# A change to a kernel

A Trainium2 kernel in raw Bass. Each change is traced through the code before it is run; then its result is given, and at the end why.

## The inputs

From the reference program:

~~~python
kernel_name = 'mk_prb_d2_jaxref_r8_4e878e'
~~~

The reference program's inputs, by name, type and shape:

~~~text
L0_attn_x: float32 [16, 512, 128]
L0_attn_W_DQ: float32 [64, 8]
L0_attn_W_UQ: float32 [8, 64]
L0_attn_W_DKV: float32 [128, 8]
L0_attn_W_UKV: float32 [16, 128]
L0_attn_W_QR: float32 [64, 8]
L0_attn_W_KR: float32 [64, 8]
L0_attn_W_O: float32 [8, 8]
L0_attn_q_norm_w: float32 [8]
L0_attn_k_norm_w: float32 [8]
L0_ffn_W_r: float32 [128, 128]
L0_ffn_W_k: float32 [128, 128]
L0_ffn_W_v: float32 [128, 128]
L0_ffn_mu_r: float32 [128]
L0_ffn_mu_k: float32 [128]
L1_attn_w_qkv: float32 [128, 384]
L1_attn_w_proj: float32 [128, 128]
L1_attn_b_proj: float32 [128]
L1_ffn_fc1_A: float32 [32, 128, 64]
L1_ffn_fc1_B: float32 [32, 64, 512]
L1_ffn_fc2_A: float32 [32, 512, 64]
L1_ffn_fc2_B: float32 [32, 64, 128]
L1_ffn_fc1_logits: float32 [32]
L1_ffn_fc2_logits: float32 [32]
~~~

## The kernel

This version passes the check below. Parts that the changes do not touch are left out, as marked.

~~~python
import collections
import math
from contextlib import ExitStack
from itertools import zip_longest
import numpy as np
import concourse.bass as bass
from concourse import mybir
F32 = mybir.dt.float32
BF16 = mybir.dt.bfloat16
I32 = mybir.dt.int32
U16 = mybir.dt.uint16
ALU = mybir.AluOpType
ACT = mybir.ActivationFunctionType
AX_X = mybir.AxisListType.X
P = 128
NB, T, D = 16, 512, 128
H, HD = 16, 8
NT = T // P
G = 4
NG = H // G
FF = 512
NF = FF // P
PRIM, RANK = 32, 64
NC = PRIM * RANK // P
VW = 32
SCALE = float(HD) ** -0.5
LN_EPS = 1e-5
RMS_EPS = 1.1920929e-07
NEG = -1e30
TWO_ONES = 1.0 + 0x3F80 / 2.0 ** 23
PHI = (1.0 + math.sqrt(5.0)) / 2.0
GELU_C, GELU_K = 0.7978845608028654, 0.044715
Q_PARTS = (0, 0, 1, 0, 1, 2)
K_PARTS = (0, 1, 0, 2, 1, 0)
TERMS = len(Q_PARTS)
BROW = 48
BIAS_ROWS = 4 * 3
MROW = BROW + BIAS_ROWS
KROWS = MROW + 2
E, HALF = 2, P // 2
STACK_DMAS = 2 * E * TERMS
MROW_DMAS = 2
FIRST, LAST = -2, NB
COMPOSE_FROM = 24
ST_BANKS, MAX_BANKS = 2, 4
PACKS = {
    0: (((0, 0),), ((2, 0), (2, 2)), ((0, 1),), ((1, 0), (3, 0)), ((0, 2),), ((1, 1), (3, 1)), ((0, 3),),
        ((2, 1), (2, 3)), ((1, 2), (3, 2)), ((1, 3), (3, 3))),
    1: tuple(((kt, j),) for kt in range(NT) for j in (1, 0, 3, 2)),
}
TILES = [[(p, pack, tile) for p, pack in enumerate(PACKS[layer]) for tile in pack] for layer in range(2)]
PACK_ROWS = len(PACKS[0])
EXPS = [len(PACKS[layer]) for layer in range(2)]
def beside_tiles(layer):
    seen, order = collections.Counter(), []
    for _, _, (kt, j) in TILES[layer]:
        e, qt = 1 - j % E, NT - 1 - kt
        order.append((e + E * seen[e, qt], qt))
        seen[e, qt] += 1
    return order
BESIDE = [beside_tiles(layer) for layer in range(2)]
def max_blocks(i):
    _, pack, tile = TILES[0][i]
    qt = BESIDE[0][i][1]
    if qt == 1:
        column, diagonal = 2 * P * pack.index(tile), (P, 3 * P)
    elif qt == NT - 1:
        column, diagonal = 0, (3 * P,)
    else:
        column, diagonal = (0 if qt == 2 else 3 * P), (2 * P, 3 * P)
    return column, (diagonal if tile == pack[-1] else None)
def max_column(j, qt):
    return 2 * NT * (j % E) + NT * (j // E) + qt
def place(layer, kt, j):
    if layer == 1:
        return G * kt + j, 0, T
    width = T - P * kt
    row, column = {0: (j, 0), 1: (G + j, 0), 3: (G + j, T - P), 2: (2 * G + j % 2, 2 * P * (j // 2))}[kt]
    return row, column, width
WORK_USES = {
    0: {"OT0": (1, 0, -1), "MT0": (4, 0, 0), "FR": (6, 1, 1), "FK": (8, 0, 1), "FV": (13, 0, 1),
# ... lines 82 to 89 left out
OTHER_WORK = {
    0: {"MIX": (0, 1), "LN": (4, 2), "NORM": (7, 2), "VALUES": (15, 1), "POST": (21, -1), "STORE": (22, -1),
        "SQUARE": (32, 2), "MEAN": (34, 2), "ROOT": (38, 2), "SCALE_QK": (43, 2)},
    1: {"LN": (4, 2), "NORM": (16, 2), "BESIDE": (22, -1), "STORE": (32, -1)},
}
USES = [sorted(((n, use[2]) for n, use in WORK_USES[layer].items()), key=lambda n: WORK_USES[layer][n[0]][0])
        for layer in range(2)]
def bf16_parts(x):
    parts, left = [], np.asarray(x, np.float64)
    for _ in range(3):
        bits = left.astype(np.float32).view(np.uint32)
        bits = ((bits + 0x7FFF + ((bits >> 16) & 1)) >> 16).astype(np.uint32)
        parts.append(bits.astype(np.uint16))
        left = left - (bits << 16).view(np.float32).astype(np.float64)
    return parts
def position_tables():
# ... lines 106 to 111 left out
    def sign_bits(x):
        return np.where(x > 0, 0x3F80, np.where(x < 0, 0xBF80, 0)).astype(np.uint16)
    q_rows, k_rows = np.zeros((BIAS_ROWS, T), np.uint16), np.zeros((BIAS_ROWS, T), np.uint16)
    for n, (query, key) in enumerate(((p, f1), (g * p, f2))):
        q_rows[3 * n:3 * n + 3], k_rows[3 * n:3 * n + 3] = bf16_parts(query), sign_bits(key)
    for n, (query, key) in enumerate(((g * g, -f1 * p), (g, -f2 * p)), start=2):
        q_rows[3 * n:3 * n + 3], k_rows[3 * n:3 * n + 3] = sign_bits(query), bf16_parts(key)
    near = np.exp(-np.abs(pos[:, None] - pos[None, :])) + np.float32(1e-8)
    near = near.astype(np.float64) / np.exp((f1 + f2 * g)[None, :] * (p[:, None] - p[None, :]) * SCALE)
    near = np.stack([near[P * b:P * b + P, P * b:P * b + P].T for b in range(NT)], axis=1)
    return order, q_rows, k_rows, near.astype(np.float32)
class Body:
    def __init__(self, layer, number, i=None):
        self.layer, self.number, self.i = layer, number, i
        self.beside = None
    def has(self, off):
        return 0 <= self.number + off < NB
    def parity(self, off):
        return (self.number + off) % 2
    def due(self, name, slot):
        at = {**WORK_USES[self.layer], **OTHER_WORK[self.layer]}[name]
        return at[0] == slot and self.has(at[-1])
    def out(self, name, slot, more=0):
        at, later, off = WORK_USES[self.layer][name]
        return at + later + more == slot and self.has(off)
    def after(self, name, slot, later):
        at, off = OTHER_WORK[self.layer][name]
        return at + later == slot and self.has(off)
    def count(self, per, extra=0, off=0):
        fixed = per * (self.number + off) + extra
        return fixed if self.i is None else self.i * (2 * per) + fixed
    def packs(self, layer, u, number, off=0):
        return EXPS[layer] * (NG * (self.number + off) + u) + number
    def use(self, name):
        table = USES[self.layer]
        before = sum(1 for n in range(FIRST, self.number) for _, off in table if 0 <= n + off < NB)
        for n, off in table:
            if n == name:
                break
            before += self.has(off)
        return before if self.i is None else self.i * (2 * len(table)) + before
    def other_layers_uses(self, name):
        other = self.beside
        slot = WORK_USES[self.layer][name][0] + (other.layer == 0)
        table = USES[other.layer]
        before = sum(1 for n in range(FIRST, other.number) for _, off in table if 0 <= n + off < NB)
        return before + sum(1 for n, off in table if WORK_USES[other.layer][n][0] < slot and other.has(off))
def run(body):
    for _ in body:
        pass
def run_first_layer(eng, body):
    for n in range(FIRST + 2, LAST - 1):
        run(body(Body(0, n)))
def run_both_layers(body, n):
    old, new = Body(0, LAST - 1 + n), Body(1, FIRST + n)
    old.beside, new.beside = new, old
    for _ in zip_longest(body(old), body(new)):
        pass
def run_second_layer(eng, body):
    for n in range(FIRST + 2, LAST + 1):
        run(body(Body(1, n)))
def wait(eng, sem, value):
    if not isinstance(value, int) or value > 0:
        eng.wait_ge(sem, value)
def wait_apart(eng, sem, value, passed):
    if not isinstance(value, int):
        eng.wait_ge(sem, value)
        eng.sem_inc(passed, 1)
    elif value > 0:
        eng.wait_ge(sem, value)
def build(nc, a, out):
    x_in = a["L0_attn_x"]
    x1_dram = nc.dram_tensor("x1_between_layers", (NB, T, D), F32).ap()
    parts_dram = nc.dram_tensor("parts_scratch", (2, 3, P, T), BF16).ap()
# ... lines 186 to 193 left out
    with ExitStack() as ctx:
        def sb(name, shape, dt=F32):
            return ctx.enter_context(nc.sbuf_tensor(name, shape, dt))
        def sem(name):
            return ctx.enter_context(nc.semaphore(name))
        s1 = ctx.enter_context(nc.psum_tensor("scores_for_max", [P, MAX_BANKS, T], F32))
        st = ctx.enter_context(nc.psum_tensor("scores_transposed", [P, ST_BANKS, T], F32))
        acc = ctx.enter_context(nc.psum_tensor("pv_acc", [P, T], F32))
        work = ctx.enter_context(nc.psum_tensor("work", [P, T], F32))
        stacks = sb("stacks", [P, 2, 2, H // E * T], BF16)
# ... lines 204 to 211 left out
        x_tile = sb("x_tile", [P, NT, D])
        xn = sb("xn", [P, NT, D])
# ... lines 214 to 225 left out
        mv = sb("mv", [P, NT, 2])
        rstd = sb("rstd", [P, NT])
# ... lines 228 to 230 left out
        maxs = sb("maxs", [P, 2, G * NT])
        msp = sb("msp", [P, 2, G * NT], BF16)
# ... lines 233 to 267 left out
        setup_pool = sem("setup_pool")
# ... lines 269 to 271 left out
        S = []
        for layer in range(2):
# ... lines 274 to 284 left out
        ENGINES = 5
        SETUP_LOADS, LATER_LOADS = 18, 10
        def border(eng, n):
            eng.drain().then_inc(ready, 1)
            eng.wait_ge(ready, ENGINES * n)
# ... lines 290 to 293 left out
        def load_for_compose(eng, n):
            stage, name = compose_loads[n]
            eng.dma_start(stage.rearrange("p (c n) -> p c n", c=NC),
                          a[name].rearrange("(c p) n -> p c n", p=P)).then_inc(compose_in[n], 16)
        @block.sync
        def _(sp):
# ... lines 300 to 321 left out
            def body(B):
                s, layer = S[B.layer], B.layer
                def load_stack(side):
                    wait_apart(sp, s["parts_stored"], B.count(32, 32, 1), passed)
                    wait_apart(sp, s["st_ready"], B.count(NG * EXPS[layer], 0), passed)
                    dst = (qs, ks)[side][B.parity(1)]
                    for t, part in enumerate((Q_PARTS, K_PARTS)[side]):
                        heads = parts_dram[side, part].rearrange("(h e d) n -> e d h n", e=E, d=HD)
                        for e in range(E):
                            row = HALF * e + HD * t
                            sp.dma_start(dst[row:row + HD, :, :], heads[e]).then_inc(s["stack_loaded"], 16)
                def load_x(off):
                    wait_apart(sp, s["xn_done"], B.count(NT, 0, off), passed)
                    sp.dma_start(x_tile[:], x_src[layer][B.count(1, off)].rearrange("(t p) f -> p t f", p=P)
                                 ).then_inc(s["x_loaded"], 16)
                for u in range(NG):
                    if u == 0 and B.number == FIRST:
                        load_x(2)
                    off = (u + 1) // NG
                    nu = (u + 1) % NG
                    if B.has(off):
                        wait_apart(sp, s["work_taken"], B.use(f"MT{u}") + 1, passed)
                        for part in range(2):
                            sp.dma_start(
                                qs[B.parity(off)][MROW + part::HALF, G // E * nu:G // E * nu + G // E, :]
                                .rearrange("e j (x n) -> e (j x) n", n=P),
                                mT[2 * NT * E * part:2 * NT * E * (part + 1), :]).then_inc(s["mrow_loaded"], 16)
                    if u == 0 and B.has(-1):
                        if layer == 0:
                            wait(sp, s["post"], B.count(2, 0, -1))
                        elif B.has(-2):
                            sp.wait_ge(s["work_taken"], Body(1, B.number - 1).use("PR") + 1)
                        sp.dma_start(x_res[:], x_src[layer][B.count(1, -1)].rearrange("(t p) f -> p t f", p=P)
                                     ).then_inc(s["res_loaded"], 16)
                    if u < 2 and B.has(1) and (layer == 1 or u == 0):
                        load_stack(u)
                        if layer == 0:
                            load_stack(1)
                    if u == 2 and B.has(3):
                        load_x(3)
                    if u == 3 and B.has(2):
                        wait_apart(sp, s["stack_loaded"], B.count(16 * STACK_DMAS, 0, 2), passed)
                        for side in range(2):
                            wait_apart(sp, s["part2_done"], B.count(2, side + 1, 2), passed)
                            sp.dma_start(parts_dram[side].rearrange("a f n -> f a n"), parts[:, side]
                                         ).then_inc(s["parts_stored"], 16)
                    yield
# ... lines 369 to 377 left out
            run(first)
            sp.wait_ge(setup_pool, 5)
            run(body(Body(0, FIRST + 1)))
            run_first_layer(sp, body)
            old = S[0]
            sp.wait_ge(old["xn_done"], NT * NB)
            sp.wait_ge(old["x_stored"], 16 * NT * (LAST - 2))
            sp.wait_ge(old["stack_loaded"], 16 * STACK_DMAS * NB)
# ... lines 386 to 401 left out
        def _(pe):
# ... lines 403 to 414 left out
            def compose_first(slot):
                c = (slot - COMPOSE_FROM) // 2
                if slot < COMPOSE_FROM or slot % 2 or c >= NC:
                    return
                if c == 0:
                    pe.wait_ge(setup_dve, 6)
                    pe.wait_ge(compose_in[1], 16)
                last = mm(st[:, 0, :], stage_a1[:, P * c:P * c + P], stage_b1[:, FF * c:FF * c + FF],
                          start=(c == 0), stop=(c == NC - 1))
                if c == NC - 1:
                    last.then_inc(setup_pe, 1)
            def compose_second(slot):
                f, c = slot // NC, slot % NC
                if slot == 0:
                    pe.wait_ge(setup_dve, 7)
                    pe.wait_ge(compose_in[2], 16)
                last = mm(st[:, 1, P * f:P * f + P], stage_a2[:, FF * c + P * f:FF * c + P * f + P],
                          stage_b2[:, P * c:P * c + P], start=(c == 0), stop=(c == NC - 1))
                if slot == NF * NC - 1:
                    last.then_inc(setup_pe, 1)
            def body(B):
                s, layer = S[B.layer], B.layer
                def claim(name):
                    wait(pe, s["work_taken"], B.use(name))
                    if B.beside:
                        wait(pe, S[B.beside.layer]["work_taken"], B.other_layers_uses(name))
                def taken_out(name):
                    pe.wait_ge(s["work_taken"], B.use(name) + 1)
                def pv(off, pu, kt):
# ... lines 444 to 447 left out
                    if kt == 0:
                        wait(pe, s["acc_taken"], B.count(NG, pu, off))
                        if pu == 0 and layer == 0:
                            pe.wait_ge(s["vals_done"], B.count(1, 1, off))
# ... lines 452 to 459 left out
                def scores_t(u, i):
# ... lines 461 to 463 left out
                    if (kt, j) == pack[0]:
                        wait(pe, s["exp_done"], B.packs(layer, u, number) - ST_BANKS + 1)
                    q0 = P * kt if layer == 0 else 0
                    column = place(layer, kt, j)[1]
# ... lines 468 to 471 left out
                    if (kt, j) == pack[-1]:
                        last.then_inc(s["st_ready"], 1)
                def scores_max(off, su, i):
                    if su == 0 and i == 0:
                        pe.wait_ge(s["stack_loaded"], B.count(16 * STACK_DMAS, 16 * STACK_DMAS, off))
# ... lines 477 to 480 left out
                    if tile == pack[0]:
                        wait(pe, s["red_done"], before - MAX_BANKS + 1)
                    j, qt = BESIDE[layer][i]
                    bank, column = s1[:, before % MAX_BANKS, :], 0
# ... lines 485 to 507 left out
                def other(slot):
# ... lines 509 to 517 left out
                    if B.due(f"MT{u}", slot):
                        claim(f"MT{u}")
                        pe.wait_ge(s["msplit"], B.count(2 * NG, 2 * mu_ + 2, mo))
                        tr(work[0:2 * G * NT, 0:P // 2].bitcast(BF16), msp[:].rearrange("p a b -> p (a b)"),
                           identb[:]).then_inc(full, 1)
                    if B.due("XT", slot):
                        claim("XT")
                        pe.wait_ge(s["xn_done"], B.count(NT, NT, 2))
                        for t in range(NT):
                            last = tr(work[:, P * t:P * t + P], xn[:, t, :], ident[:])
# ... lines 528 to 625 left out
            run_both_layers(body, 0)
            pe.wait_ge(S[0]["red_done"], NG * EXPS[0] * NB)
            run_both_layers(body, 1)
            border(pe, 1)
# ... lines 630 to 632 left out
        def _(act):
# ... lines 634 to 640 left out
            def body(B):
                s, layer = S[B.layer], B.layer
                full, taken = s["work_full"], s["work_taken"]
                def filled(name):
                    act.wait_ge(full, B.use(name) + 1)
                def other(slot):
                    u = slot // 16
                    mo, mu_ = (u + 1) // NG, (u + 1) % NG
                    if B.out(f"MT{u}", slot):
                        filled(f"MT{u}")
                        wait(act, s["mrow_loaded"], B.count(NG * 16 * MROW_DMAS, 16 * MROW_DMAS * mu_, mo))
                        fn(mT[:], work[0:2 * G * NT, 0:P // 2].bitcast(BF16), ACT.Copy).then_inc(taken, 1)
                    if B.out("XT", slot):
# ... lines 654 to 660 left out
                    if layer == 0:
# ... lines 662 to 667 left out
                        for t in range(NT):
                            if B.out(f"PJ{t}", slot):
                                filled(f"PJ{t}")
                                if t == 0:
                                    wait(act, s["vals_done"], B.count(1, 0, 2))
                                fn(big[:, t, :], work[:], ACT.Copy).then_inc(taken, 1)
                        if B.due("VALUES", slot):
                            wait(act, s["pv_done"], B.count(NG * NT, 0))
                            fn(vals[:, B.parity(1), :, :, 0:HD],
                               big[:, :, 3 * P:4 * P].rearrange("p t (h d) -> p t h d", h=H), ACT.Copy
# ... lines 678 to 684 left out
                        if B.due("SQUARE", slot):
                            act.wait_ge(taken, B.use("PJ3") + 1)
                            fn(sqr[:], big[:, :, 0:2 * P], ACT.Square).then_inc(s["sq_done"], 1)
                        if B.due("ROOT", slot):
                            act.wait_ge(s["rms"], B.count(4, 3, 2))
                            fn(rrms[:], ssq[:], ACT.Sqrt).then_inc(s["root_done"], 1)
                    else:
                        for f in range(NF):
                            if B.out(f"H{f}", slot):
                                filled(f"H{f}")
                                wait(act, s["hidden_done"], B.count(NF, f, 1))
                                fn(fd[:], work[:], ACT.Copy)
                                fn(fa[:], work[:], ACT.Square, scale=GELU_K ** 0.5).then_inc(taken, 1)
# ... lines 698 to 703 left out
                        if B.out("VP", slot):
                            filled("VP")
                            wait(act, s["pv_done"], B.count(NG * NT, 0))
                            fn(vals[:, B.parity(1), :, :, 0:HD].rearrange("p t h d -> p (t h) d"),
                               work[:].rearrange("p (x d) -> p x d", d=HD), ACT.Copy).then_inc(taken, 1)
                        if B.out("Y", slot):
                            filled("Y")
                            if B.has(-1):
                                act.wait_ge(s["beside_done"], B.count(2, 2, -1))
                            fn(ffn[:, B.parity(1)].rearrange("p t d -> p (t d)"), work[:], ACT.Copy
                               ).then_inc(taken, 1)
                def first_part(side):
                    filled(("QT", "KT")[side])
                    wait(act, s["parts_stored"], B.count(32, 0, 2))
                    fn(parts[:, side, 0, :], work[:], ACT.Copy).then_inc(s["part0_done"], 1)
                def second_part(side):
                    act.wait_ge(taken, B.use(("QT", "KT")[side]) + 1)
                    fn(parts[:, side, 1, :], rest[:, side], ACT.Copy).then_inc(s["part1_done"], 1)
                for u in range(NG):
                    for kt in range(NT):
                        for j in range(G):
                            number, pack, tile = TILES[layer][4 * kt + j]
                            if B.has(0) and tile == pack[-1]:
                                if layer == 0 and number == 0:
                                    wait(act, s["pv_done"], B.count(NG * NT, NT * (u - 1)))
                                if layer == 1 and j == 0:
                                    wait(act, s["pv_done"], B.count(NG * NT, NT * (u - 1) + kt + 1))
                                act.wait_ge(s["st_ready"], B.count(NG * EXPS[layer], EXPS[layer] * u + number + 1))
                                row = place(layer, *tile)[0] + (PACK_ROWS * (u % 2) if layer == 0 else 0)
                                fn(probs[:, row, :], st[:, B.packs(layer, u, number) % ST_BANKS, :], ACT.Exp, scale=SCALE
                                   ).then_inc(s["exp_done"], 1)
                            eo, eu = (-1, NG - 1) if u == 0 else (0, u - 1)
                            if j == 1 and kt == NT - 1 and B.has(eo):
                                act.wait_ge(s["pv_done"], B.count(NG * NT, NT * eu + NT, eo))
                                if B.has(-1 if u < 2 else 0):
                                    filled(f"OT{u}")
                                fn(accS[:], acc[:], ACT.Copy).then_inc(s["acc_taken"], 1)
                            other(16 * u + 4 * kt + j)
                            yield
            run(body(Body(0, FIRST)))
            act.wait_ge(setup_pool, 5)
            run(body(Body(0, FIRST + 1)))
            act.wait_ge(stage_free, 3)
# ... lines 747 to 755 left out
        def _(dve):
            v = nc.vector
            def weigh(l):
                dve.wait_ge(compose_in[3 * l], 16)
                rows = (stage_a1, stage_b2)[l].rearrange("p (c n) -> p c n", c=NC)
                v.tensor_tensor(rows, rows, lcol[:, l, :].unsqueeze(2).broadcast_to([P, NC, P]),
                                ALU.mult).then_inc(setup_dve, 1)
            def set_up():
                dve.wait_ge(setup_in, 16 * SETUP_LOADS)
# ... lines 765 to 773 left out
                for l in range(2):
                    last = v.reduce_max(lst[:, l, 0:1], lall[:, l, :], AX_X)
                last.then_inc(rep_chain, 1)
                dve.wait_ge(rep_chain, 1)
                for l in range(2):
                    last = v.tensor_scalar(lst[:, l, 1:2], lst[:, l, 0:1], -1.0, None, ALU.mult)
                last.then_inc(setup_dve, 1)
                dve.wait_ge(setup_act, 2)
# ... lines 782 to 785 left out
                for l in range(2):
                    for two, rows in enumerate((slice(0, 64), slice(64, P))):
                        own = lall[rows, l, :].rearrange("p (c two) -> p two c", two=2)[:, two, :]
                        last = v.tensor_scalar(lcol[rows, l, :], own, lst[rows, l, 3:4], None, ALU.mult)
                last.then_inc(rep_chain, 1)
                dve.wait_ge(rep_chain, 3)
                dve.wait_ge(setup_pe, 2)
                v.tensor_tensor(wcat[:], s1[:, 0, :].rearrange("p (a n) -> p a n", a=4),
                                blocks[:].unsqueeze(1).broadcast_to([P, 4, P]), ALU.mult)
                v.tensor_tensor(normw[:, 1, :], normw[:, 0, :], normw[:, 1, :], ALU.mult).then_inc(rep_chain, 1)
                dve.wait_ge(rep_chain, 4)
                other_map = wcat[:, 2, :].rearrange("p (h d) -> p h d", h=H)
                v.tensor_tensor(other_map, other_map, normw[:, 0, :].unsqueeze(1).broadcast_to([P, H, HD]), ALU.mult)
                v.memset(xnT[:, :, 0:1], 0.0).then_inc(setup_dve, 1)
                weigh(0)
            def before_second_body():
                weigh(1)
                dve.wait_ge(later_in, 16 * LATER_LOADS)
                v.tensor_scalar(mu[:, 2:4], mu[:, 0:2], -1.0, 1.0, ALU.mult, ALU.add).then_inc(rep_chain, 1)
                dve.wait_ge(rep_chain, 5)
            def after_second_body():
                dve.wait_ge(setup_pe, 3)
                v.tensor_copy(w1[:], st[:, 0, :]).then_inc(stage_free, 1)
                dve.wait_ge(setup_pe, 4)
                v.tensor_scalar(w2[:].rearrange("p f d -> p (f d)"), st[:, 1, :], 0.5, None, ALU.mult
                                ).then_inc(stage_free, 1)
                v.memset(vals[:, 1], 0.0).then_inc(rep_chain, 1)
                dve.wait_ge(rep_chain, 6)
                v.memset(vals[:, 1, :, :, HD:HD + 1].rearrange("p t h d -> p (t h) d"), 1.0
                         ).then_inc(stage_free, 1)
            def body(B):
                s, layer = S[B.layer], B.layer
                full, taken = s["work_full"], s["work_taken"]
                def filled(name):
                    dve.wait_ge(full, B.use(name) + 1)
                def taken_out(name):
                    dve.wait_ge(taken, B.use(name) + 1)
                def link(op, name, per, n, off):
                    op.then_inc(s[name], 1)
                    dve.wait_ge(s[name], B.count(per, n, off))
                def first(u, kt):
                    mo, mu_ = (u + 1) // NG, (u + 1) % NG
                    if kt == 0 and B.has(mo):
                        m = maxs[:, mu_ % 2, :]
                        dve.wait_ge(s["red_done"], B.packs(layer, mu_ + 1, 0, mo))
                        link(v.tensor_scalar(msp[:, 0, :], m, -1.0, None, ALU.mult),
                             "msplit", 2 * NG, 2 * mu_ + 1, mo)
                        v.scalar_tensor_tensor(out=msp[:, 1, :], in0=m, scalar=-1.0, in1=msp[:, 0, :],
                                               op0=ALU.mult, op1=ALU.subtract).then_inc(s["msplit"], 1)
                def other(slot):
                    u = slot // 16
                    oo, ou = (-1, u + 2) if u < 2 else (0, u - 2)
                    if B.out(f"OT{u}", slot):
                        filled(f"OT{u}")
                        heads = work[:].rearrange("p (t j c) -> p t j c", t=NT, j=G)
                        link(v.reciprocal(rsum[:], heads[:, :, :, HD]), "rec", NG, ou + 1, oo)
                        if ou == 0 and layer == 0 and B.has(oo - 1):
                            dve.wait_ge(s["post"], B.count(2, 2, oo - 1))
                        v.tensor_tensor(
                            att[:, :, G * HD * ou:G * HD * (ou + 1)].rearrange("p t (j d) -> p t j d", j=G),
                            heads[:, :, :, 0:HD], rsum[:].unsqueeze(3).broadcast_to([P, NT, G, HD]),
                            ALU.mult).then_inc(taken, 1)
                    if B.due("LN", slot):
                        dve.wait_ge(s["x_loaded"], B.count(16, 16, 2))
                        for t in range(NT):
                            last = v.bn_stats(stats[:, t, :], x_tile[:, t, :])
                        last.then_inc(s["ln"], 1)
                        wait_apart(dve, s["ln"], B.count(3, 1, 2), passed)
                        for t in range(NT):
                            last = v.bn_aggr(mv[:, t, :], stats[:, t, :])
                        link(last, "ln", 3, 2, 2)
                        v.tensor_scalar(mv[:, :, 1], mv[:, :, 1], LN_EPS, None, ALU.add).then_inc(s["ln"], 1)
                    if B.due("NORM", slot):
                        dve.wait_ge(s["pow_ln"], B.count(1, 1, 2))
                        for t in range(NT):
                            v.tensor_scalar(xn[:, t, :], x_tile[:, t, :], mv[:, t, 0:1], rstd[:, t:t + 1],
                                            ALU.subtract, ALU.mult).then_inc(s["xn_done"], 1)
                    for side, name in enumerate(("QT", "KT")):
                        if B.out(name, slot, 1):
                            leave_rest(side)
                    if layer == 0:
                        if B.due("MIX", slot):
                            xt = xnT[:, B.parity(1), :]
                            for n, mix in enumerate((fa, fb)):
                                link(v.tensor_scalar(mix[:], xt[:, 1:T + 1], mu[:, n:n + 1], None, ALU.mult),
                                     "mix_done", 4, 2 * n + 1, 1)
                                v.scalar_tensor_tensor(out=mix[:], in0=xt[:, 0:T], scalar=mu[:, 2 + n:3 + n],
                                                       in1=mix[:], op0=ALU.mult, op1=ALU.add
                                                       ).then_inc(s["mix_done"], 1)
                        if B.out("FV", slot):
                            filled("FV")
                            v.scalar_tensor_tensor(out=fa[:], in0=fc[:], scalar=1.0, in1=work[:],
                                                   op0=ALU.add, op1=ALU.mult).then_inc(taken, 1)
                        if B.due("MEAN", slot):
                            dve.wait_ge(s["sq_done"], B.count(1, 1, 2))
                            link(v.reduce_sum(ssq[:].rearrange("p (t x) -> p t x", t=NT),
                                              sqr[:].rearrange("p t (x d) -> p t x d", d=HD), AX_X),
                                 "rms", 4, 1, 2)
                            link(v.tensor_scalar(ssq[:], ssq[:], 1.0 / HD, RMS_EPS, ALU.mult, ALU.add),
                                 "rms", 4, 2, 2)
                            v.reciprocal(ssq[:], ssq[:]).then_inc(s["rms"], 1)
                        if B.due("SCALE_QK", slot):
                            dve.wait_ge(s["root_done"], B.count(1, 1, 2))
                            qk = big[:, :, 0:2 * P].rearrange("p t (x d) -> p t x d", d=HD)
                            v.tensor_tensor(qk, qk, rrms[:].rearrange("p (t x) -> p t x", t=NT)
                                            .unsqueeze(3).broadcast_to([P, NT, 2 * H, HD]), ALU.mult
                                            ).then_inc(s["rms"], 1)
                    else:
# ... lines 894 to 897 left out
                                gelu_outer(f)
                        if B.out("PR", slot):
                            filled("PR")
                            dve.wait_ge(s["beside_done"], B.count(2, 2, -1))
                            wait(dve, s["x_stored"], B.count(16 * NT, 0, -1))
                            v.tensor_tensor(x_new[:].rearrange("p t d -> p (t d)"), work[:],
                                            x_res[:].rearrange("p t d -> p (t d)"), ALU.add).then_inc(taken, 1)
                def leave_rest(side):
                    filled(("QT", "KT")[side])
                    dve.wait_ge(s["part0_done"], B.count(2, side + 1, 2))
                    v.tensor_tensor(rest[:, side], work[:], parts[:, side, 0, :], ALU.subtract).then_inc(taken, 1)
                def gelu_inner(f):
                    taken_out(f"H{f}")
                    v.scalar_tensor_tensor(out=fb[:], in0=fa[:], scalar=1.0, in1=fd[:], op0=ALU.add,
                                           op1=ALU.mult).then_inc(s["gelu"], 1)
                def gelu_outer(f):
                    dve.wait_ge(s["tanh_done"], B.count(NF, f + 1, 1))
                    v.scalar_tensor_tensor(out=big[:, f, :], in0=fc[:], scalar=1.0, in1=fd[:],
                                           op0=ALU.add, op1=ALU.mult).then_inc(s["hidden_done"], 1)
                for u in range(NG):
                    for kt in range(NT):
                        first(u, kt)
                        so, su = (0, u + 2) if u < 2 else (1, u - 2)
                        for j in range(NT):
                            m = NT * kt + j
                            number, pack, tile = TILES[layer][m]
                            if B.has(so) and layer == 0 and tile == pack[-1]:
                                dve.wait_ge(s["s1_ready"], B.packs(0, su, number + 1, so))
                                bank = s1[:, B.packs(0, su, number, so) % MAX_BANKS, :]
                                jh, qt = BESIDE[0][m]
                                column = max_column(jh, qt)
                                if qt == 1:
                                    v.reduce_max(maxs[:, su % 2, column - NT:column + 1:NT],
                                                 bank.rearrange("p (b n) -> p b n", b=2), AX_X
                                                 ).then_inc(s["red_done"], 1)
                                elif qt == 0:
                                    wide = max_column(jh, 2)
                                    v.reduce_max(maxs[:, su % 2, wide:wide + 1], bank[:, 0:3 * P], AX_X)
                                    v.reduce_max(maxs[:, su % 2, column:column + 1], bank[:, 3 * P:T], AX_X
                                                 ).then_inc(s["red_done"], 1)
                                else:
                                    v.reduce_max(maxs[:, su % 2, column:column + 1], bank, AX_X
                                                 ).then_inc(s["red_done"], 1)
                            if B.has(so) and layer == 1 and j % 2 == 1:
                                dve.wait_ge(s["s1_ready"], B.packs(1, su, m + 1, so))
                                column = max_column(*BESIDE[1][m - 1])
                                bank = (B.packs(1, su, m, so) - 1) % MAX_BANKS
                                v.reduce_max(maxs[:, su % 2, :].rearrange("p (e x) -> p e x", e=E)[:, :, column],
                                             s1[:, bank:bank + 2, :], AX_X).then_inc(s["red_done"], 2)
                            other(16 * u + 4 * kt + j)
                            yield
            for slot, _ in enumerate(body(Body(0, FIRST))):
                if slot == OTHER_WORK[0]["NORM"][0]:
                    set_up()
            before_second_body()
            run(body(Body(0, FIRST + 1)))
            after_second_body()
            run_first_layer(dve, body)
            dve.wait_ge(S[0]["part2_done"], 2 * NB)
            run_both_layers(body, 0)
            dve.wait_ge(S[0]["work_taken"], Body(0, LAST).use("OT0"))
            run_both_layers(body, 1)
            border(dve, 1)
            run_second_layer(dve, body)
            border(dve, 2)
        @block.gpsimd
        def _(pool):
            g = nc.gpsimd
            g.memset(half[:], -0.5).then_inc(setup_pool, 1)
            pool.wait_ge(setup_pool, 1)
            g.memset(a_batch[:], T)
            def clear_first_buffers():
                g.memset(vals[:, 0], 0.0).then_inc(setup_pool, 1)
                g.memset(stacks[:, :, 0, :].bitcast(F32), 0.0).then_inc(setup_pool, 1)
                g.memset(stacks[:, :, 1, :].bitcast(F32), TWO_ONES).then_inc(setup_pool, 1)
                pool.wait_ge(setup_pool, 4)
                g.memset(vals[:, 0, :, :, HD:HD + 1].rearrange("p t h d -> p (t h) d"), 1.0).then_inc(setup_pool, 1)
                pool.wait_ge(setup_pool, 5)
            def body(B):
                s, layer = S[B.layer], B.layer
                def third_part(side):
                    pool.wait_ge(s["part1_done"], B.count(2, side + 1, 2))
                    g.tensor_tensor(parts[:, side, 2, :], rest[:, side], parts[:, side, 1, :],
                                    ALU.subtract).then_inc(s["part2_done"], 1)
                def store():
                    first = B.i is None and B.number == 1
                    if not first:
                        wait(pool, s["x_stored"], B.count(16 * NT, 0, -1))
                        g.tensor_tensor(slots_now[:, layer, :], slots_now[:, layer, :], a_batch[:], ALU.add
                                        ).then_inc(s["slots_moved"], 1)
                        wait_apart(pool, s["slots_moved"], B.count(1, 0, -1), passed)
                    if layer == 0:
                        pool.wait_ge(s["post"], B.count(2, 2, -1))
                    else:
                        pool.wait_ge(s["work_taken"], B.use("PR") + 1)
                    for t in range(NT):
                        g.indirect_dma_start(x_dst[layer],
                                             bass.IndirectOffsetOnAxis(slots_now[:, layer, t:t + 1], 0),
                                             x_new[:, t, :], None).then_inc(s["x_stored"], 16)
                def other(slot):
                    if B.due("STORE", slot):
                        store()
                    if B.after("LN", slot, 1):
                        pool.wait_ge(s["ln"], B.count(3, 3, 2))
                        g.tensor_tensor(rstd[:], mv[:, :, 1], half[:, 0:NT], ALU.pow).then_inc(s["pow_ln"], 1)
                    if layer == 0:
                        if B.out("FK", slot, 1):
                            pool.wait_ge(s["work_taken"], B.use("FK") + 1)
                            g.tensor_tensor(fd[:], fd[:], fd[:], ALU.mult).then_inc(s["kact_done"], 1)
                        if B.due("POST", slot):
                            pool.wait_ge(s["work_taken"], B.use("OT1") + 1)
                            pool.wait_ge(s["res_loaded"], B.count(16, 16, -1))
                            wait(pool, s["x_stored"], B.count(16 * NT, 0, -1))
                            g.tensor_tensor(x_new[:], x_res[:], att[:], ALU.add).then_inc(s["post"], 1)
                            pool.wait_ge(s["post"], B.count(2, 1, -1))
                            g.tensor_tensor(x_new[:], x_new[:], ffn[:, B.parity(-1)], ALU.add
                                            ).then_inc(s["post"], 1)
                        if B.after("SCALE_QK", slot, 1):
                            pool.wait_ge(s["rms"], B.count(4, 4, 2))
                            k = big[:, :, P:2 * P]
                            kh = k.rearrange("p t (h d) -> p t h d", h=H)
                            g.tensor_tensor(kh, kh, normw[:, 1, :].unsqueeze(1).unsqueeze(1)
                                            .broadcast_to([P, NT, H, HD]), ALU.mult).then_inc(s["k_done"], 1)
                            pool.wait_ge(s["k_done"], B.count(2, 1, 2))
                            g.tensor_tensor(k, k, big[:, :, 2 * P:3 * P], ALU.add).then_inc(s["k_done"], 1)
                    else:
                        if B.due("BESIDE", slot):
                            pool.wait_ge(s["res_loaded"], B.count(16, 16, -1))
                            g.tensor_tensor(x_res[:], x_res[:], ffn[:, B.parity(-1)], ALU.add
                                            ).then_inc(s["beside_done"], 1)
                            pool.wait_ge(s["beside_done"], B.count(2, 1, -1))
                            g.tensor_tensor(x_res[:], x_res[:], bproj[:].unsqueeze(1).broadcast_to([P, NT, D]),
                                            ALU.add).then_inc(s["beside_done"], 1)
                    for side, name in enumerate(("QT", "KT")):
                        if B.out(name, slot, 3):
                            third_part(side)
                def mask(off, u, kt):
                    exps = max(n for n, pack in enumerate(PACKS[0]) if (kt, G - 1) in pack) + 1
                    wait_apart(pool, s["exp_done"], B.count(NG * EXPS[0], EXPS[0] * u + exps, off), passed)
                    row, column, width = place(0, kt, 0)
                    row += PACK_ROWS * (u % 2)
                    if kt == 2:
                        diag = probs[:, row:row + G // 2, :].rearrange("p a (b n) -> p (a b) n", n=width)[:, :, 0:P]
                    else:
                        diag = probs[:, row:row + G, column:column + P]
                    g.affine_select(out=diag, in_=diag, compare_op=ALU.is_ge, fill=0.0, base=0,
                                    pattern=[[0, G], [1, P]], channel_multiplier=-1).then_inc(s["masked"], 1)
                for u in range(NG):
                    for kt in range(NT):
                        if layer == 0:
                            mo, mu_ = (-1, NG - 1) if u == 0 else (0, u - 1)
                            if kt < NT - 1 and B.has(mo):
                                mask(mo, mu_, kt + 1)
                            if kt == NT - 1 and B.has(0):
                                mask(0, u, 0)
                        if B.has(0) and layer == 1:
                            pool.wait_ge(s["exp_done"], B.count(64, 16 * u + 4 * kt + 4))
                            diag = probs[:, G * kt:G * kt + G, P * kt:P * kt + P]
                            g.tensor_tensor(diag, diag, near_bias[:, kt, :].unsqueeze(1).broadcast_to([P, G, P]),
                                            ALU.mult).then_inc(s["emul_pool"], 1)
                        for j in range(G):
                            other(16 * u + 4 * kt + j)
                            yield
            for slot, _ in enumerate(body(Body(0, FIRST))):
                if slot == OTHER_WORK[0]["NORM"][0]:
                    clear_first_buffers()
            run(body(Body(0, FIRST + 1)))
            pool.wait_ge(later_in, 16 * LATER_LOADS)
            run_first_layer(pool, body)
            run_both_layers(body, 0)
            run_both_layers(body, 1)
            border(pool, 1)
            run_second_layer(pool, body)
            border(pool, 2)
def kernel(**inputs):
    import numpy as _np
# ... lines 1074 to 1093 left out
    send["ident"] = _np.eye(P, dtype=_np.float32)
    send["causal"] = _np.where(n[None, :] > n[:, None], NEG, 0.0).astype(_np.float32)
    send["blocks"] = (n[None, :] // HD == n[:, None] // HD).astype(_np.float32)
    pos = _np.mod(_np.arange(T, dtype=_np.float32) * _np.float32((1.0 + _np.sqrt(5.0)) / 2.0), _np.float32(1.0))
    send["ebias"] = (_np.exp(-_np.abs(pos[:, None] - pos[None, :])) + _np.float32(1e-8)).astype(_np.float32)
    nc = _bacc.Bacc("TRN2", target_bir_lowering=False, num_devices=1)
    arrays, args = {}, {}
    for name, value in send.items():
        value = _np.ascontiguousarray(value)
        arrays[f"in_{name}_dram"] = value
        args[name] = nc.dram_tensor(f"in_{name}_dram", value.shape, _mybir.dt.from_np(value.dtype),
                                    kind="ExternalInput").ap()
    out = nc.dram_tensor("out_0_dram", (NB, T, D), _mybir.dt.float32, kind="ExternalOutput").ap()
# ... lines 1107 to 1110 left out
~~~

## The check

Each version is built for the chip and then run in the instruction-level simulator with its race detector on. The run must end, and the outputs must be finite and agree with the reference within bounds. A version can fail by a data race, a semaphore race, a deadlock, NaN or inf, wrong values, a read of memory that it has not written, or a refusal by the build. The simulator fills memory that was never written with NaN and refuses most reads of bytes that still belong to an earlier tile.

## Change 1, to the kernel above

~~~diff
--- before.py
+++ after.py
@@ -823,15 +823,6 @@
                 def link(op, name, per, n, off):
                     op.then_inc(s[name], 1)
                     dve.wait_ge(s[name], B.count(per, n, off))
-                def first(u, kt):
-                    mo, mu_ = (u + 1) // NG, (u + 1) % NG
-                    if kt == 0 and B.has(mo):
-                        m = maxs[:, mu_ % 2, :]
-                        dve.wait_ge(s["red_done"], B.packs(layer, mu_ + 1, 0, mo))
-                        link(v.tensor_scalar(msp[:, 0, :], m, -1.0, None, ALU.mult),
-                             "msplit", 2 * NG, 2 * mu_ + 1, mo)
-                        v.scalar_tensor_tensor(out=msp[:, 1, :], in0=m, scalar=-1.0, in1=msp[:, 0, :],
-                                               op0=ALU.mult, op1=ALU.subtract).then_inc(s["msplit"], 1)
                 def other(slot):
                     u = slot // 16
                     oo, ou = (-1, u + 2) if u < 2 else (0, u - 2)
@@ -855,11 +846,6 @@
                             last = v.bn_aggr(mv[:, t, :], stats[:, t, :])
                         link(last, "ln", 3, 2, 2)
                         v.tensor_scalar(mv[:, :, 1], mv[:, :, 1], LN_EPS, None, ALU.add).then_inc(s["ln"], 1)
-                    if B.due("NORM", slot):
-                        dve.wait_ge(s["pow_ln"], B.count(1, 1, 2))
-                        for t in range(NT):
-                            v.tensor_scalar(xn[:, t, :], x_tile[:, t, :], mv[:, t, 0:1], rstd[:, t:t + 1],
-                                            ALU.subtract, ALU.mult).then_inc(s["xn_done"], 1)
                     for side, name in enumerate(("QT", "KT")):
                         if B.out(name, slot, 1):
                             leave_rest(side)
@@ -916,11 +902,12 @@
                                            op0=ALU.add, op1=ALU.mult).then_inc(s["hidden_done"], 1)
                 for u in range(NG):
                     for kt in range(NT):
-                        first(u, kt)
                         so, su = (0, u + 2) if u < 2 else (1, u - 2)
                         for j in range(NT):
                             m = NT * kt + j
                             number, pack, tile = TILES[layer][m]
+                            if B.has(so) and m == 0:
+                                wait(dve, s["msplit"], B.count(2 * NG, 2 * (su - 1), so))
                             if B.has(so) and layer == 0 and tile == pack[-1]:
                                 dve.wait_ge(s["s1_ready"], B.packs(0, su, number + 1, so))
                                 bank = s1[:, B.packs(0, su, number, so) % MAX_BANKS, :]
@@ -969,7 +956,7 @@
             def clear_first_buffers():
                 g.memset(vals[:, 0], 0.0).then_inc(setup_pool, 1)
                 g.memset(stacks[:, :, 0, :].bitcast(F32), 0.0).then_inc(setup_pool, 1)
-                g.memset(stacks[:, :, 1, :].bitcast(F32), TWO_ONES).then_inc(setup_pool, 1)
+                g.memset(stacks[:, :, 1, :].bitcast(F32), -TWO_ONES).then_inc(setup_pool, 1)
                 pool.wait_ge(setup_pool, 4)
                 g.memset(vals[:, 0, :, :, HD:HD + 1].rearrange("p t h d -> p (t h) d"), 1.0).then_inc(setup_pool, 1)
                 pool.wait_ge(setup_pool, 5)
@@ -1000,6 +987,11 @@
                     if B.after("LN", slot, 1):
                         pool.wait_ge(s["ln"], B.count(3, 3, 2))
                         g.tensor_tensor(rstd[:], mv[:, :, 1], half[:, 0:NT], ALU.pow).then_inc(s["pow_ln"], 1)
+                    if B.due("NORM", slot):
+                        pool.wait_ge(s["pow_ln"], B.count(1, 1, 2))
+                        for t in range(NT):
+                            g.tensor_scalar(xn[:, t, :], x_tile[:, t, :], mv[:, t, 0:1], rstd[:, t:t + 1],
+                                            ALU.subtract, ALU.mult).then_inc(s["xn_done"], 1)
                     if layer == 0:
                         if B.out("FK", slot, 1):
                             pool.wait_ge(s["work_taken"], B.use("FK") + 1)
@@ -1042,8 +1034,18 @@
                         diag = probs[:, row:row + G, column:column + P]
                     g.affine_select(out=diag, in_=diag, compare_op=ALU.is_ge, fill=0.0, base=0,
                                     pattern=[[0, G], [1, P]], channel_multiplier=-1).then_inc(s["masked"], 1)
+                def split_max(u):
+                    mo, mu_ = (u + 1) // NG, (u + 1) % NG
+                    if B.has(mo):
+                        m = maxs[:, mu_ % 2, :]
+                        pool.wait_ge(s["red_done"], B.packs(layer, mu_ + 1, 0, mo))
+                        g.tensor_copy(msp[:, 0, :], m).then_inc(s["msplit"], 1)
+                        pool.wait_ge(s["msplit"], B.count(2 * NG, 2 * mu_ + 1, mo))
+                        g.tensor_tensor(msp[:, 1, :], m, msp[:, 0, :], ALU.subtract).then_inc(s["msplit"], 1)
                 for u in range(NG):
                     for kt in range(NT):
+                        if kt == 0:
+                            split_max(u)
                         if layer == 0:
                             mo, mu_ = (-1, NG - 1) if u == 0 else (0, u - 1)
                             if kt < NT - 1 and B.has(mo):
~~~

### Trace

1. The hunks, in order.
 - DVE `first(u, kt)` is deleted: it wrote -max into `msp[:, 0]`, its remainder into `msp[:, 1]`, and raised `msplit` twice.
 - DVE `NORM` is deleted: it waited on `pow_ln`, wrote `xn` and raised `xn_done`.
 - The DVE loop loses its `first` call and gains a wait on `msplit` at `m == 0`.
 - Pool's `stacks[:, :, 1, :].bitcast(F32)` memset takes `-TWO_ONES`.
 - Pool `other` gains `NORM`.
 - Pool gains `split_max(u)`, which writes +max and its remainder into `msp`, called at `kt == 0`.

2. The deleted `first` waited on `red_done` at `packs(layer, mu_ + 1, 0, mo)`; the deleted `NORM` waited on `pow_ln`. Both waits reappear on Pool. Does DVE lose an ordering it needed? Within DVE, `maxs` was read and later overwritten by the same queue. That pair now spans two engines, which is what the new `msplit` wait is for.

3. Count of the new wait. At group u = 0, `so, su = 0, 2`, and the value is 8·n + 2·(2-1) = 8n + 2, so the split of group 0 of batch n is complete. DVE then writes `maxs[:, 0]`, the half that group 0 used. At u = 1, su = 3 gives 8n + 4: group 1 is split, and half 1 is free. At u = 2, su = 0, so = 1 gives 8(n+1) - 2 = 8n + 6: group 2 is split, half 0. At u = 3, 8(n+1) covers group 3, half 1. For the first batch (n = -1, u = 2) the value is -2 and `wait` skips it. The second increment of each split sits on the `tensor_tensor` that reads `m` last, so the overwrite is ordered.

4. Does `msp` get overwritten while PE still transposes it? `split_max` for group g waits until every reduction of g is in `red_done`; those follow `s1_ready` from PE. MT0 is at slot 4, so the transpose for the preceding group precedes the last score packs of the next group in PE's program. The Trainium skill's TensorE page says matmuls start and complete in program order, so the `red_done` wait covers that read. Pool's read of `msp[:, 0]` after writing it stands behind `pool.wait_ge(s["msplit"], B.count(2 * NG, 2 * mu_ + 1, mo))`, and PE's MT wait is for `2 * mu_ + 2`. All increments of `msplit` now come from Pool alone.

5. `NORM` on Pool. `rstd` is written on Pool by `pow` and read behind the `pow_ln` wait. `mv[:, :, 0]` and `x_tile` are covered by Pool's earlier `ln` wait of 3 per batch, which follows DVE's `x_loaded` wait. Could DVE's next LN overwrite `mv` while Pool still reads it? LN waits on `x_loaded`, whose load waits on `xn_done` at NT per earlier batch, so all four Pool reads are complete. The overwrite of `xn` against PE's XT read: Pool's `third_part` of the previous body waits on `part1_done`, reached through ACT, DVE's `leave_rest` and PE's QT, a later PE step than XT in that chain. Parts of that PE code are left out, but the printed waits give an ordering route.

6. Deadlock question: Pool at the start of group u waits for reductions that DVE issues in group u-1. Pool has by then issued everything of group u-1, and no printed DVE wait in u-1 needs a Pool step of u. DVE's new wait at group u asks for the split of su-2 = u, which Pool does at the start of group u-1, ahead of that point. With n = -1, u = 3, Pool splits group 0 of batch 0 after DVE reduces it at u = 2. No cycle appears, and in the interleaved bodies the layers have separate semaphores.

7. Operands: all of `maxs`, `msp`, `xn`, `x_tile`, `mv`, `rstd` are SBUF tensors, so the ban on Pool touching PSUM is not met. The subtraction with fp32 and bf16 inputs has the same shape as `third_part`. The two pointer scalars of `NORM` share fp32.

8. Values. The old scheme put -max in the query rows against key rows of 1.0; the new one puts +max there, so every key element must be -1.0. Does `-TWO_ONES` write that? `TWO_ONES = 1.0 + 0x3F80 / 2.0 ** 23` has fp32 bits 0x3F803F80: sign 0, exponent 127, mantissa 0x003F80. Viewed as bf16, both halves are 0x3F80, which is 1.0 twice. Negating the fp32 number flips only bit 31, giving 0xBF803F80. The low half, the even bf16 element, stays 0x3F80 = +1.0; the high half, the odd element, is 0xBF80 = -1.0.

9. Does anything printed overwrite those rows? `load_stack` writes rows `HALF * e + HD * t` up to 48 per half, the tables take rows 48 to 59, and the `mT` DMA writes rows 60 and 61 of `qs` only. The views `qs` and `ks` are defined in left-out lines, but a buffer preset to ones, beside one preset to zero, serves the key rows matched with the max rows. No printed line negates the even elements.

10. Effect: for even keys the exponent becomes SCALE·(s + max), for odd keys SCALE·(s - max). The unnormalised even probabilities are too large by exp(2·SCALE·max) against the odd ones. Normalisation by the sum column does not cancel a factor that varies by key. For layer 0, q and k are RMS-normed over 8 elements, so max is modest and exp stays finite; overflow would need an exponent of about 88, which nothing printed suggests.

11. Weighing: the moved work is ordered by `red_done`, `msplit`, `pow_ln` and the `xn_done`/`x_loaded` chain. The sign error is on every schedule and touches every row of attention having both an even and an odd key. The forecast is finite outputs that disagree with the reference, with a small remainder for overflow.

Verdict before the run: it gives wrong values (chance of passing: 3 in 100).

### Result

The version produced NaN or inf.

~~~text
NonfiniteError: dt.float32@scores_transposed_set:[[1024, 128], [1, 512]]_acted has 7 nonfinite elements, 0.01068115234375%
~~~

## Trying a fix

Step 8 names the fault: `-TWO_ONES` leaves even bf16 keys at +1.0. `scores_transposed` is `st`, feeding `ACT.Exp`; the 7 nonfinite elements of 128 by 512 are 0.01068 percent, so `s + max` overflowed there. Both halves must be 0xBF80, supplied where the key rows are preset.

~~~diff
--- before.py
+++ after.py
@@ -957,5 +957,5 @@
                 g.memset(vals[:, 0], 0.0).then_inc(setup_pool, 1)
                 g.memset(stacks[:, :, 0, :].bitcast(F32), 0.0).then_inc(setup_pool, 1)
-                g.memset(stacks[:, :, 1, :].bitcast(F32), -TWO_ONES).then_inc(setup_pool, 1)
+                g.memset(stacks[:, :, 1, :].bitcast(F32), -1.0 - 0xBF80 / 2.0 ** 23).then_inc(setup_pool, 1)
                 pool.wait_ge(setup_pool, 4)
                 g.memset(vals[:, 0, :, :, HD:HD + 1].rearrange("p t h d -> p (t h) d"), 1.0).then_inc(setup_pool, 1)
~~~

The new constant is exactly representable in fp32 with bits 0xBF80BF80, so every key element is -1.0 and the exponent becomes `s - max` throughout. No count or space changes. The remaining risk is a wait cycle that the early failure hid: in layer 1 Pool reaches `NORM` at slot 16 only after a wait on `exp_done`, and the PE slot of `XT` is left out. That risk seems small. Chance of passing: 87 in 100.

The patched version passed the check.

The run confirms that the preset supplies -1.0 in both halves, and the wait cycle feared around `NORM` and `XT` did not appear; the patched version was not run on a chip. The patch cures the fault, adds no ordering and keeps all the moved work on Pool. That the preset rows meet the max rows rests partly on the left-out `qs` and `ks`. `TWO_ONES` has no printed use left and could be removed.

## Why change 1 failed

The rule is that a float's sign is one bit, so negating an fp32 word changes the sign of only one of two bf16 values packed in it. Before the change `first` wrote -max into `msp`, and `TWO_ONES` held two positive ones, so no packed word had to be negated.

With `scale=SCALE`, about 0.354, fp32 exp overflows once s + max passes about 251. A maximum above about 125 at an even key is enough. A chip would store the same wrong sign bits, so even keys would be mis-weighted even where exp stays finite.

The trace in hindsight. Steps 8 and 9 found the cause; step 10 went wrong on the symptom. It said "For layer 0, q and k are RMS-normed over 8 elements, so max is modest", and closed on "nothing printed suggests" overflow. That assumed both operands stay bounded and never asked about layer 1.

After the norm, Pool runs `g.tensor_tensor(k, k, big[:, :, 2 * P:3 * P], ALU.add)`, adding a term outside the normalised columns `0:2 * P`. The steps `SQUARE`, `MEAN`, `ROOT` and `SCALE_QK` stand under `layer == 0`, so no such bound is printed for layer 1. The message does not say which layer overflowed.

The row maximum is subtracted so that exp needs no bound on the scores, and adding it for even keys removes that protection. Step 11 ranked wrong final values first, though a nonfinite exp output is met earlier, at the activation itself. Its view that the moved work is ordered agrees with the pass of the patched version.

To carry over. When a constant packs two bf16 values in one fp32 word, negate each half's sign bit. When the fault reverses a softmax max subtraction, test exp for overflow in every layer before forecasting finite wrong values.
